# A change to a kernel

A Trainium2 kernel in raw Bass. Each change is traced through the code before it is run; then its result is given, and at the end why.

## The inputs

From the reference program:

~~~python
kernel_name = 'mk_dlrm_tower_d1_rec_r8_3c10ce'
~~~

The reference program's inputs, by name, type and shape:

~~~text
dense_ctx: float32 [2048, 16]
ids: int32 [2048, 39]
tbl_0: float32 [1000, 64]
tbl_1: float32 [12500, 64]
tbl_2: float32 [125000, 64]
tbl_3: float32 [12500, 64]
tbl_4: float32 [1000, 64]
tbl_5: float32 [1250, 64]
tbl_6: float32 [1250, 64]
tbl_7: float32 [125000, 64]
tbl_8: float32 [1250, 64]
tbl_9: float32 [12500, 64]
tbl_10: float32 [125000, 64]
tbl_11: float32 [1000, 64]
tbl_12: float32 [12500, 64]
tbl_13: float32 [12500, 64]
tbl_14: float32 [12500, 64]
tbl_15: float32 [1000, 64]
tbl_16: float32 [1250, 64]
tbl_17: float32 [1000, 64]
tbl_18: float32 [1000, 64]
tbl_19: float32 [12500, 64]
tbl_20: float32 [1000, 64]
tbl_21: float32 [1000, 64]
tbl_22: float32 [12500, 64]
tbl_23: float32 [1000, 64]
tbl_24: float32 [1000, 64]
tbl_25: float32 [1250, 64]
tbl_26: float32 [1000, 64]
tbl_27: float32 [1250, 64]
tbl_28: float32 [1000, 64]
tbl_29: float32 [1250, 64]
tbl_30: float32 [1000, 64]
tbl_31: float32 [1000, 64]
tbl_32: float32 [1000, 64]
tbl_33: float32 [1000, 64]
tbl_34: float32 [1250, 64]
tbl_35: float32 [1000, 64]
tbl_36: float32 [1000, 64]
tbl_37: float32 [1000, 64]
tbl_38: float32 [1000, 64]
W_top1: float32 [757, 512]
b_top1: float32 [512]
W_top2: float32 [512, 256]
b_top2: float32 [256]
W_top3: float32 [256, 1]
~~~

## The kernel

This version passes the check below. Lines that stand in the diff are not repeated here, as marked.

~~~python
import concourse.bass as bass
from concourse import mybir
from contextlib import ExitStack
VOCABS = [1000, 12500, 125000, 12500, 1000, 1250, 1250, 125000, 1250, 12500, 125000, 1000, 12500,
          12500, 12500, 1000, 1250, 1000, 1000, 12500, 1000, 1000, 12500, 1000, 1000, 1250, 1000,
          1250, 1000, 1250, 1000, 1000, 1000, 1000, 1250, 1000, 1000, 1000, 1000]
BATCH = 2048
DIM = 64
P = 128
NF = len(VOCABS)
NPAIR = NF * (NF - 1) // 2
NDENSE = 16
H1, H2 = 512, 256
R = 32
KINDS = [dict(vocab=1000, q=32, fpg=4), dict(vocab=1250, q=40, fpg=3)]
A_FIELDS = [f for f, v in enumerate(VOCABS) if v == 1000]
B_FIELDS = [f for f, v in enumerate(VOCABS) if v == 1250]
SMALL = A_FIELDS + B_FIELDS
NS = len(SMALL)
GROUPS = []
for fields, kind in ((A_FIELDS, KINDS[0]), (B_FIELDS, KINDS[1])):
    for first in range(0, len(fields), kind["fpg"]):
        n = min(kind["fpg"], len(fields) - first)
        GROUPS.append((kind["q"], n, len(fields) * 0 + first + (0 if kind is KINDS[0] else len(A_FIELDS)),
                       n * kind["q"]))
NG = len(GROUPS)
NGA = sum(g[0] == 32 for g in GROUPS)
MEDIUM = [f for f, v in enumerate(VOCABS) if v == 12500]
MR, MQ = 100, 125
DENSE_MEDIUM = MEDIUM[:1]
GATHERED = MEDIUM[1:] + [f for f, v in enumerate(VOCABS) if v == 125000]
NGAT = len(GATHERED)
ORDER = SMALL + DENSE_MEDIUM + GATHERED
NL = NS + 1
POS = {f: i for i, f in enumerate(ORDER)}
TILES = BATCH // P
# ... lines 37 to 48 stand in the diff
          c_field, c_part, c_pow2, c_onehot, c_select, c_ident, y_out):
    fp32, bf16, fp16, i32 = mybir.dt.float32, mybir.dt.bfloat16, mybir.dt.float16, mybir.dt.int32
    u32 = mybir.dt.uint32
    ALU = mybir.AluOpType
    ACT = mybir.ActivationFunctionType
    AX = mybir.AxisListType
    ctx = ExitStack()
    with ctx:
        def sb(name, shape, dt):
            return ctx.enter_context(nc.sbuf_tensor(name, shape, dt))
        def sem(name):
            return ctx.enter_context(nc.semaphore(name))
        ids_s = sb("ids_s", [P, TILES, NF], i32)
        ids_f = sb("ids_f", [NL, BATCH], i32)
# ... lines 63 to 69 stand in the diff
        mrows = sb("mrows", [MQ, MR * DIM], fp32)
        sums = sb("sums", [P, NG * R + MR], fp32)
# ... lines 72 to 87 stand in the diff
        s_parts = sb("s_parts", [SK, CHUNK], bf16)
        rowv = sb("rowv", [P, 2, CHUNK], fp32)
        z = sb("z", [P, KC - 1, CHUNK], fp32)
        zlast = sb("zlast", [LAST_K, BATCH], fp32)
        w1_s = sb("w1_s", [P, KC, H1], fp32)
        w2_s = sb("w2_s", [P, H1 // P, H2], fp32)
        w3_s = sb("w3_s", [P, H2 // P], fp32)
        b1_s = sb("b1_s", [P, H1 // P], fp32)
        b2_s = sb("b2_s", [P, H2 // P], fp32)
        h1_s = sb("h1_s", [P, H1 // P, CHUNK], fp32)
# ... lines 98 to 105 stand in the diff
        ld_part = sem("ld_part")
        ld_pow2 = sem("ld_pow2")
        ld_onehot = sem("ld_onehot")
        ld_select = sem("ld_select")
        ld_ident = sem("ld_ident")
        ld_rows = [sem(f"ld_rows{g}") for g in range(NG)]
        ld_mrows = [sem(f"ld_mrows{i}") for i in range(2)]
        ld_w = sem("ld_w")
        ld_dense = sem("ld_dense")
        quot_clear = sem("quot_clear")
        sums_clear = sem("sums_clear")
        prep = sem("prep")
        quot_ready = sem("quot_ready")
        bcast_ready = sem("bcast_ready")
        hot_ready = sem("hot_ready")
        mhot_ready = sem("mhot_ready")
        blocks_ready = sem("blocks_ready")
        looked_mm = sem("looked_mm")
# ... lines 124 to 135 stand in the diff
        cut_b_ready = sem("cut_b_ready")
        parts_ready = sem("parts_ready")
        select_ready = sem("select_ready")
        rowv_ready = sem("rowv_ready")
        z_ready = sem("z_ready")
        h1_ready = sem("h1_ready")
        h1_relu = sem("h1_relu")
        h2_ready = sem("h2_ready")
        h2_relu = sem("h2_relu")
        y_ready = sem("y_ready")
        y_copied = sem("y_copied")
# ... lines 147 to 153 stand in the diff
        def _(sp):
            nc.sync.sem_inc(y_stored, 16)
            sp.dma_start(ids_f[:, :], ids_field).then_inc(ld_ids, 16)
# ... lines 157 to 172 stand in the diff
        def _(pool):
            pool.wait_ge(ld_ids_s, 16)
            with nc.gpsimd.Fori(0, CHUNKS // SLOTS) as it:
                for s in range(SLOTS):
                    pool.wait_ge(grows_used[s], it + 1)
                    nc.gpsimd.tensor_copy(
                        index[:, s, :, :], ids_s[:, bass.ds(it * (SLOTS * TPC) + s * TPC, TPC), NL:NF]
                    ).then_inc(index_ready, 1)
                    pool.wait_ge(index_ready, s + 1)
                    for t in range(TPC):
                        for j in range(NGAT):
                            nc.gpsimd.indirect_dma_start(
                                out=grows[:, s, t, j, :], out_offset=None, in_=gathered[j],
                                in_offset=bass.IndirectOffsetOnAxis(ap=index[:, s, t, j:j + 1].bitcast(u32), axis=0),
                            ).then_inc(gathered_in[s], 16)
                nc.gpsimd.sem_clear(index_ready)
# ... lines 189 to 240 stand in the diff
            def link(ins):
                chain[0] += 1
                ins.then_inc(prep, 1)
                dve.wait_ge(prep, chain[0])
# ... lines 245 to 376 stand in the diff
                        pe.wait_ge(hot_ready, b * NG + 1)
                    elif g >= 7:
                        pe.wait_ge(hot_ready, b * NG + g - 5)
                    nc.tensor.matmul(ps[0:used, g % 7, :], onehot_w[:, g, 0:used], quot[:, bass.ds(b * 512, 512)],
                                     start=True, stop=True).then_inc(bcast_ready, 1)
                pe.wait_ge(mhot_ready, b + 1)
                nc.tensor.matmul(ps[0:MQ, 7, :], onehot_w[:, NG, 0:MQ], quot[:, bass.ds(b * 512, 512)],
                                 start=True, stop=True).then_inc(bcast_ready, 1)
# ... lines 385 to 457 stand in the diff
    import concourse.bacc as bacc
    from concourse.bass_utils import run_bass_kernel_spmd
    f32 = np.float32
    arrays = {}
    ids = np.ascontiguousarray(inputs["ids"])[:, ORDER]
    arrays["ids_sample"] = np.ascontiguousarray(ids.reshape(TILES, P, NF).transpose(1, 0, 2))
    arrays["ids_field"] = np.ascontiguousarray(ids[:, :NL].T)
    def filled(f, rows):
        table = np.asarray(inputs[f"tbl_{f}"])
        return np.concatenate([table, table[:rows - table.shape[0]]]).reshape(-1, R * DIM)
    arrays["rows_a"] = np.concatenate([filled(f, 32 * R) for f in A_FIELDS]).reshape(NGA, P, R * DIM)
    arrays["rows_b"] = np.concatenate([filled(f, 40 * R) for f in B_FIELDS])
    arrays["medium"] = np.asarray(inputs[f"tbl_{DENSE_MEDIUM[0]}"]).reshape(MQ, MR * DIM)
    for j, f in enumerate(GATHERED):
        arrays[f"gathered_{j}"] = np.asarray(inputs[f"tbl_{f}"])
    arrays["dense_t"] = np.ascontiguousarray(np.asarray(inputs["dense_ctx"]).T)
    arrays["w1"] = np.asarray(inputs["W_top1"])
    arrays["b1"] = np.ascontiguousarray(np.asarray(inputs["b_top1"]).reshape(H1 // P, P).T)
    arrays["w2"] = np.asarray(inputs["W_top2"])
    arrays["b2"] = np.ascontiguousarray(np.asarray(inputs["b_top2"]).reshape(H2 // P, P).T)
    arrays["w3"] = np.ascontiguousarray(np.asarray(inputs["W_top3"]).reshape(H2 // P, P).T)
    c_field = np.zeros((NL, 2), f32)
    c_field[:, 0], c_field[:, 1] = (R - 1) / 2, 1 / R
    c_field[NS:, 0], c_field[NS:, 1] = (MR - 1) / 2, 1 / MR
    part = np.arange(P)
    c_part = np.zeros((P, 12), f32)
    c_part[:, 0] = part
    for k in range(4):
        c_part[:, 1 + k] = part // 32 == k
    for k in range(3):
# ... lines 488 to 501 stand in the diff
    for n, (i, j) in enumerate(zip(rows, cols)):
        c_select[:, POS[i], 0, n] = 1
        c_select[:, POS[j], 1, n] = 1
    arrays["c_field"], arrays["c_part"], arrays["c_pow2"], arrays["c_onehot"] = c_field, c_part, c_pow2, c_onehot
    arrays["c_select"] = c_select.reshape(SK, 2, KC * P).astype(ml_dtypes.bfloat16)
    arrays["c_ident"] = np.eye(P, dtype=f32)
    nc = bacc.Bacc("TRN2", target_bir_lowering=False, num_devices=1)
    ap = {n: nc.dram_tensor(n, a.shape, mybir.dt.from_np(a.dtype), kind="ExternalInput").ap() for n, a in arrays.items()}
    y = nc.dram_tensor("y_out", (1, BATCH), mybir.dt.float32, kind="ExternalOutput").ap()
    tower(nc, ap["ids_sample"], ap["ids_field"], ap["rows_a"], ap["rows_b"], ap["medium"],
          [ap[f"gathered_{j}"] for j in range(NGAT)], ap["dense_t"], ap["w1"], ap["b1"], ap["w2"], ap["b2"],
          ap["w3"], ap["c_field"], ap["c_part"], ap["c_pow2"], ap["c_onehot"], ap["c_select"], ap["c_ident"], y)
    r = run_bass_kernel_spmd(nc, [arrays], core_ids=[0])
    return r.results[0]["y_out"].reshape(BATCH, 1)
~~~

## The check

Each version is built for the chip and then run in the instruction-level simulator with its race detector on. The run must end, and the outputs must be finite and agree with the reference within bounds. A version can fail by a data race, a semaphore race, a deadlock, NaN or inf, wrong values, a read of memory that it has not written, or a refusal by the build. The simulator fills memory that was never written with NaN and refuses most reads of bytes that still belong to an earlier tile.

## Change 1, to the kernel above

~~~diff
--- before.py
+++ after.py
@@ -37,12 +37,13 @@
 CHUNK = 256
 TPC = CHUNK // P
 CHUNKS = BATCH // CHUNK
-SLOTS = 4
+SLOTS = 2
 RING = 4
 KC = (NPAIR + NDENSE + P - 1) // P
 LAST_PAIRS = NPAIR - (KC - 1) * P
 LAST_K = LAST_PAIRS + NDENSE
 PARTS = 3
+QK = 32 + NS
 SK = PARTS * NF
 ROUND = 12582912.0
 def tower(nc, ids_sample, ids_field, rows_a, rows_b, medium, gathered, dense_t, w1, b1, w2, b2, w3,
@@ -63,7 +64,7 @@
         field_c = sb("field_c", [NL, 2], fp32)
         part_c = sb("part_c", [P, 12], fp32)
         pow2 = sb("pow2", [P, 7], i32)
-        onehot_w = sb("onehot_w", [65, NG + 1, P], fp16)
+        onehot_w = sb("onehot_w", [QK, NG + 1, P], fp16)
         select_w = sb("select_w", [SK, 2, KC * P], bf16)
         ident = sb("ident", [P, P], fp32)
         rows = sb("rows", [P, RING, R * DIM], fp32)
@@ -72,16 +73,16 @@
         rest = sb("rest", [P, NG * R + MR], fp32)
         sum_parts = sb("sum_parts", [P, PARTS, NG * R + MR], bf16)
         blocks = sb("blocks", [P, PARTS, NG, P], bf16)
-        quot = sb("quot", [65, BATCH], fp16)
+        quot = sb("quot", [QK, BATCH], fp16)
         hot = sb("hot", [P, NG + 1, BATCH], bf16)
         mquot = sb("mquot", [P, 2, TILES], fp32)
         mlow = sb("mlow", [P, TILES], i32)
-        bits = sb("bits", [P, 2, 2, NS, 5], i32)
-        mbits = sb("mbits", [P, 2, 2, 7], i32)
-        looked = sb("looked", [P, TILES, NL], fp32)
+        bits = sb("bits", [P, NS, 5], i32)
+        mbits = sb("mbits", [P, 7], i32)
         index = sb("index", [P, SLOTS, TPC, NGAT], i32)
         grows = sb("grows", [P, SLOTS, TPC, NGAT, DIM], fp32)
         s_all = sb("s_all", [P, TPC, PARTS, NF], fp32)
+        gsums = sb("gsums", [P, TPC, NGAT], fp32)
         cut_a = sb("cut_a", [SK, CHUNK], bf16)
         rest_a = sb("rest_a", [SK, CHUNK], fp32)
         cut_b = sb("cut_b", [SK, CHUNK], bf16)
@@ -98,8 +99,10 @@
         h2_s = sb("h2_s", [P, H2 // P, CHUNK], fp32)
         y_s = sb("y_s", [1, CHUNK], fp32)
         ps = ctx.enter_context(nc.psum_tensor("ps", [P, 8, 512], fp32))
-        X = [ps[:, 4 * s:4 * s + 4, :].rearrange("p (t b) n -> p t (b n)", t=2) for s in range(2)]
-        B_ROW, B_COL, B_SUM, B_H2 = 4, 5, 6, 7
+        X = ps[:, 0:2, :].rearrange("p b n -> p (b n)")
+        B_H1, B_ROW, B_COL, B_SUM, B_H2 = 2, 4, 5, 6, 7
+        def h1_ps(m):
+            return ps[:, B_H1 + m // 2, m % 2 * CHUNK:(m % 2 + 1) * CHUNK]
         ld_ids = sem("ld_ids")
         ld_ids_s = sem("ld_ids_s")
         ld_field = sem("ld_field")
@@ -124,12 +127,12 @@
         bits_ready = sem("bits_ready")
         small_step = sem("small_step")
         medium_step = sem("medium_step")
-        looked_ready = [sem(f"looked_ready{u}") for u in range(2)]
+        picked = sem("picked")
         index_ready = sem("index_ready")
         gathered_in = [sem(f"gathered_in{s}") for s in range(SLOTS)]
         grows_used = [sem(f"grows_used{s}") for s in range(SLOTS)]
         rows_used = sem("rows_used")
-        s_ready = sem("s_ready")
+        sums_in = sem("sums_in")
         st_ready = sem("st_ready")
         cut_a_ready = sem("cut_a_ready")
         rest_a_ready = sem("rest_a_ready")
@@ -147,7 +150,7 @@
         y_stored = sem("y_stored")
         NW = 7
         QB = BATCH // 512
-        PAIRS = TILES // 2
+        M1, M2 = H1 // P, H2 // P
         NZ = (KC + 1) // 2
         block = ctx.enter_context(nc.Block())
         @block.sync
@@ -157,16 +160,33 @@
             sp.dma_start(field_c[:, :], c_field).then_inc(ld_field, 16)
             sp.dma_start(onehot_w[:, :, :], c_onehot).then_inc(ld_onehot, 16)
             sp.dma_start(part_c[:, :], c_part).then_inc(ld_part, 16)
-            for g, (q, n, first, used) in enumerate(GROUPS):
-                src = rows_a[g, :, :] if q == 32 else rows_b[(first - len(A_FIELDS)) * q:(first - len(A_FIELDS) + n) * q, :]
+            def load_group(g):
+                q, n, first, used = GROUPS[g]
+                at = (first - len(A_FIELDS)) * q
+                src = rows_a[g, :, :] if g < NGA else rows_b[at:at + used, :]
                 if g >= RING:
                     sp.wait_ge(rows_used, g - RING + 1)
                 sp.dma_start(rows[0:used, g % RING, :], src).then_inc(ld_rows[g], 16)
+            for g in range(RING):
+                load_group(g)
             half = MR // 2 * DIM
             for i in range(2):
-                sp.dma_start(mrows[:, i * half:(i + 1) * half], medium[:, i * half:(i + 1) * half]).then_inc(ld_mrows[i], 16)
+                sp.dma_start(mrows[:, i * half:(i + 1) * half],
+                             medium[:, i * half:(i + 1) * half]).then_inc(ld_mrows[i], 16)
+            for g in range(RING, NG):
+                load_group(g)
+            sp.dma_start(ident[:, :], c_ident).then_inc(ld_ident, 16)
+            sp.dma_start(select_w[:, :, :], c_select).then_inc(ld_select, 16)
+            sp.dma_start(zlast[LAST_PAIRS:LAST_K, :], dense_t).then_inc(ld_w, 16)
+            sp.dma_start(b1_s[:, :], b1).then_inc(ld_w, 16)
+            sp.dma_start(b2_s[:, :], b2).then_inc(ld_w, 16)
+            sp.dma_start(w3_s[:, :], w3).then_inc(ld_w, 16)
+            sp.dma_start(w1_s[:, 0:KC - 1, :],
+                         w1[0:(KC - 1) * P, :].rearrange("(c p) n -> p c n", p=P)).then_inc(ld_w, 16)
+            sp.dma_start(w1_s[0:LAST_K, KC - 1, :], w1[(KC - 1) * P:NPAIR + NDENSE, :]).then_inc(ld_w, 16)
+            sp.dma_start(w2_s[:, :, :], w2.rearrange("(c p) n -> p c n", p=P)).then_inc(ld_w, 16)
             with nc.sync.Fori(0, CHUNKS) as c:
-                sp.wait_ge(y_copied, c + 2)
+                sp.wait_ge(y_copied, c + 1)
                 sp.dma_start(y_out[:, bass.ds(c * CHUNK, CHUNK)], y_s[:, :]).then_inc(y_stored, 16)
             sp.wait_ge(y_stored, 16 * CHUNKS + 16)
         @block.gpsimd
@@ -189,52 +209,52 @@
         @block.scalar
         def _(act):
             nc.scalar.sem_inc(hot_ready, 1)
-            nc.scalar.sem_inc(y_copied, 1)
             act.dma_start(ids_s[:, :, :], ids_sample).then_inc(ld_ids_s, 16)
             act.dma_start(pow2[:, :], c_pow2).then_inc(ld_pow2, 16)
-            act.dma_start(ident[:, :], c_ident).then_inc(ld_ident, 16)
-            act.dma_start(select_w[:, :, :], c_select).then_inc(ld_select, 16)
-            act.dma_start(w1_s[:, 0:KC - 1, :], w1[0:(KC - 1) * P, :].rearrange("(c p) n -> p c n", p=P)).then_inc(ld_w, 16)
-            act.dma_start(w1_s[0:LAST_K, KC - 1, :], w1[(KC - 1) * P:NPAIR + NDENSE, :]).then_inc(ld_w, 16)
-            act.dma_start(w2_s[:, :, :], w2.rearrange("(c p) n -> p c n", p=P)).then_inc(ld_w, 16)
-            act.dma_start(w3_s[:, :], w3).then_inc(ld_w, 16)
-            act.dma_start(b1_s[:, :], b1).then_inc(ld_w, 16)
-            act.dma_start(b2_s[:, :], b2).then_inc(ld_w, 16)
-            act.dma_start(zlast[LAST_PAIRS:LAST_K, :], dense_t).then_inc(ld_w, 16)
+            act.wait_ge(ld_part, 16)
             with nc.scalar.Fori(0, QB) as b:
                 for g, (q, n, first, used) in enumerate(GROUPS):
                     act.wait_ge(bcast_ready, b * (NG + 1) + g + 1)
-                    nc.scalar.activation(hot[0:used, g, bass.ds(b * 512, 512)], ps[0:used, g % 7, :],
-                                         ACT.Relu).then_inc(hot_ready, 1)
+                    nc.scalar.activation(hot[0:used, g, bass.ds(b * 512, 512)], ps[0:used, g % 7, :], ACT.Relu,
+                                         bias=part_c[0:used, 10:11] if g < NGA else part_c[0:used, 11:12]
+                                         ).then_inc(hot_ready, 1)
             act.wait_ge(ld_w, 16 * NW)
-            with nc.scalar.Fori(0, CHUNKS) as c:
-                act.wait_ge(st_ready, c + 2)
+            def cut(c):
+                act.wait_ge(st_ready, c + 1)
                 nc.scalar.activation(cut_a[:, :], ps[0:SK, B_SUM, 0:CHUNK], ACT.Copy).then_inc(cut_a_ready, 1)
                 act.wait_ge(rest_a_ready, c + 1)
                 nc.scalar.activation(cut_b[:, :], rest_a[:, :], ACT.Copy).then_inc(cut_b_ready, 1)
-                for k in range(NZ):
-                    act.wait_ge(select_ready, c * NZ + k + 1)
-                    if k > 0:
-                        act.wait_ge(z_ready, c * NZ + k)
-                    if k < NZ - 1:
-                        nc.scalar.activation(rowv[:, :, :], ps[:, B_ROW, :].rearrange("p (a n) -> p a n", a=2),
-                                             ACT.Copy).then_inc(rowv_ready, 2)
-                    else:
-                        nc.scalar.activation(rowv[:, 0, :], ps[:, B_ROW, 0:CHUNK], ACT.Copy).then_inc(rowv_ready, 1)
-                        nc.scalar.activation(rowv[0:LAST_PAIRS, 1, :], ps[0:LAST_PAIRS, B_ROW, CHUNK:],
-                                             ACT.Copy).then_inc(rowv_ready, 1)
-                for m in range(H1 // P):
-                    act.wait_ge(h1_ready, c * (H1 // P) + m + 1)
-                    nc.scalar.activation(h1_s[:, m, :], ps[:, m, 0:CHUNK], ACT.Relu,
-                                         bias=b1_s[:, m:m + 1]).then_inc(h1_relu, 1)
-                for m in range(H2 // P):
-                    act.wait_ge(h2_ready, c * (H2 // P) + m + 1)
-                    nc.scalar.activation(h2_s[:, m, :], ps[:, B_H2 if m == 0 else B_COL, 0:CHUNK], ACT.Relu,
+            def row_factor(c, k):
+                act.wait_ge(select_ready, c * NZ + k + 1)
+                if k < NZ - 1:
+                    nc.scalar.activation(rowv[:, :, :], ps[:, B_ROW, :].rearrange("p (a n) -> p a n", a=2),
+                                         ACT.Copy).then_inc(rowv_ready, 1)
+                else:
+                    nc.scalar.activation(rowv[:, 0, :], ps[:, B_ROW, 0:CHUNK], ACT.Copy)
+                    nc.scalar.activation(rowv[0:LAST_PAIRS, 1, :], ps[0:LAST_PAIRS, B_ROW, CHUNK:],
+                                         ACT.Copy).then_inc(rowv_ready, 1)
+            def layers(c, last):
+                row_factor(c, 1)
+                row_factor(c, 2)
+                for m in range(M1):
+                    act.wait_ge(h1_ready, c * M1 + m + 1)
+                    nc.scalar.activation(h1_s[:, m, :], h1_ps(m), ACT.Relu, bias=b1_s[:, m:m + 1]).then_inc(h1_relu, 1)
+                if not last:
+                    cut(c + 1)
+                for m in range(M2):
+                    act.wait_ge(h2_ready, c * M2 + m + 1)
+                    nc.scalar.activation(h2_s[:, m, :], ps[:, B_H2, m * CHUNK:(m + 1) * CHUNK], ACT.Relu,
                                          bias=b2_s[:, m:m + 1]).then_inc(h2_relu, 1)
+                if not last:
+                    row_factor(c + 1, 0)
                 act.wait_ge(y_ready, c + 1)
                 act.wait_ge(y_stored, (c + 1) * 16)
-                nc.scalar.activation(y_s[:, :], ps[0:1, B_ROW, 0:CHUNK],
-                                     ACT.Copy).then_inc(y_copied, 1)
+                nc.scalar.activation(y_s[:, :], ps[0:1, B_SUM, CHUNK:2 * CHUNK], ACT.Copy).then_inc(y_copied, 1)
+            cut(0)
+            row_factor(0, 0)
+            with nc.scalar.Fori(0, CHUNKS - 1) as c:
+                layers(c, False)
+            layers(CHUNKS - 1, True)
         @block.vector
         def _(dve):
             chain = [0]
@@ -245,132 +265,144 @@
             nc.vector.sem_inc(mhot_ready, 1)
             for s in range(SLOTS):
                 nc.vector.sem_inc(grows_used[s], 1)
-            for u in range(2):
-                nc.vector.sem_inc(looked_ready[u], 1)
             nc.vector.memset(quot[:, :].bitcast(fp32), 0.0).then_inc(quot_clear, 1)
             nc.vector.memset(sums[:, :], 0.0).then_inc(sums_clear, 1)
             dve.wait_ge(quot_clear, 1)
-            nc.vector.memset(quot[64:65, :], 1.0).then_inc(quot_ready, 1)
             dve.wait_ge(ld_ids, 16)
             dve.wait_ge(ld_field, 16)
             link(nc.vector.tensor_scalar(ids_f[:, :].bitcast(fp32), ids_f[:, :], field_c[:, 0:1], field_c[:, 1:2],
                                          ALU.subtract, ALU.mult))
             link(nc.vector.tensor_scalar(quot[0:NL, :], ids_f[:, :].bitcast(fp32), ROUND, ROUND, ALU.add, ALU.subtract))
             nc.vector.tensor_tensor(quot[32:32 + NS, :], quot[0:NS, :], quot[0:NS, :], ALU.mult).then_inc(quot_ready, 1)
+            dve.wait_ge(ld_part, 16)
+            def one_hot_medium(b):
+                dve.wait_ge(bcast_ready, (b + 1) * (NG + 1))
+                nc.vector.tensor_scalar(hot[0:MQ, NG, b * 512:(b + 1) * 512], ps[0:MQ, 7, :], part_c[0:MQ, 0:1],
+                                        None, ALU.is_equal).then_inc(mhot_ready, 1)
+            def sum_group(g):
+                used = GROUPS[g][3]
+                dve.wait_ge(ld_rows[g], 16)
+                nc.vector.tensor_reduce(sums[0:used, g * R:(g + 1) * R],
+                                        rows[0:used, g % RING, :].rearrange("p (r d) -> p r d", d=DIM), AX.X,
+                                        ALU.add).then_inc(rows_used, 1)
+            dve.wait_ge(sums_clear, 1)
+            for g in range(RING):
+                sum_group(g)
+                if g:
+                    one_hot_medium(g - 1)
             dve.wait_ge(ld_ids_s, 16)
             mid = ids_s[:, :, NS]
             link(nc.vector.tensor_scalar(mquot[:, 0, :], mid, (MR - 1) / 2, 1.0 / MR, ALU.subtract, ALU.mult))
             link(nc.vector.tensor_scalar(mquot[:, 1, :], mquot[:, 0, :], ROUND, ROUND, ALU.add, ALU.subtract))
             link(nc.vector.scalar_tensor_tensor(out=mlow[:, :], in0=mquot[:, 1, :], scalar=-float(MR), in1=mid,
                                                 op0=ALU.mult, op1=ALU.add))
-            dve.wait_ge(ld_part, 16)
-            def one_hot_medium(b):
-                dve.wait_ge(bcast_ready, (b + 1) * (NG + 1))
-                nc.vector.tensor_scalar(hot[0:MQ, NG, b * 512:(b + 1) * 512], ps[0:MQ, 7, :], part_c[0:MQ, 0:1],
-                                        None, ALU.is_equal).then_inc(mhot_ready, 1)
-            dve.wait_ge(sums_clear, 1)
-            for g, (q, n, first, used) in enumerate(GROUPS):
-                dve.wait_ge(ld_rows[g], 16)
-                ins = nc.vector.tensor_reduce(sums[0:used, g * R:(g + 1) * R],
-                                              rows[0:used, g % RING, :].rearrange("p (r d) -> p r d", d=DIM), AX.X, ALU.add).then_inc(rows_used, 1)
-                if g % 2:
-                    one_hot_medium(g // 2)
             for i in range(2):
                 dve.wait_ge(ld_mrows[i], 16)
                 h = MR // 2
-                ins = nc.vector.tensor_reduce(
+                nc.vector.tensor_reduce(
                     sums[0:MQ, NG * R + i * h:NG * R + (i + 1) * h],
-                    mrows[:, i * h * DIM:(i + 1) * h * DIM].rearrange("p (r d) -> p r d", d=DIM), AX.X, ALU.add)
-            link(ins)
+                    mrows[:, i * h * DIM:(i + 1) * h * DIM].rearrange("p (r d) -> p r d", d=DIM), AX.X,
+                    ALU.add)
+            for g in range(RING, NG):
+                sum_group(g)
+                if g == RING:
+                    one_hot_medium(3)
+            dve.wait_ge(rows_used, NG)
             link(nc.vector.tensor_copy(sum_parts[:, 0, :], sums[:, :]))
             link(nc.vector.tensor_tensor(rest[:, :], sums[:, :], sum_parts[:, 0, :], ALU.subtract))
             link(nc.vector.tensor_copy(sum_parts[:, 1, :], rest[:, :]))
             link(nc.vector.tensor_tensor(sum_parts[:, 2, :], rest[:, :], sum_parts[:, 1, :], ALU.subtract))
             small = sum_parts[:, :, 0:NG * R].rearrange("p a (g r) -> p a g r", r=R)
             for f in range(4):
-                ins = nc.vector.tensor_scalar(blocks[:, :, 0:NGA, f * R:(f + 1) * R], small[:, :, 0:NGA, :],
-                                              part_c[:, 1 + f:2 + f], None, ALU.mult)
+                nc.vector.tensor_scalar(blocks[:, :, 0:NGA, f * R:(f + 1) * R], small[:, :, 0:NGA, :],
+                                        part_c[:, 1 + f:2 + f], None, ALU.mult)
             for f in range(3):
                 ins = nc.vector.tensor_scalar(blocks[:, :, NGA:NG, f * R:(f + 1) * R], small[:, :, NGA:NG, :],
                                               part_c[:, 5 + f:6 + f], None, ALU.mult)
             ins.then_inc(blocks_ready, 1)
             dve.wait_ge(ld_pow2, 16)
-            with nc.vector.Fori(0, PAIRS // 2) as i:
-                for u in range(2):
-                    nc.vector.tensor_tensor(
-                        bits[:, u, :, :, :],
-                        ids_s[:, bass.ds(i * 4 + 2 * u, 2), 0:NS].unsqueeze(3).broadcast_to([P, 2, NS, 5]),
-                        pow2[:, 0:5].unsqueeze(1).unsqueeze(1).broadcast_to([P, 2, NS, 5]),
-                        ALU.bitwise_and).then_inc(bits_ready, 1)
-                    dve.wait_ge(looked_mm, i * 2 + u + 1)
-                    nc.vector.tensor_tensor(
-                        mbits[:, u, :, :],
-                        mlow[:, bass.ds(i * 4 + 2 * u, 2)].unsqueeze(2).broadcast_to([P, 2, 7]),
-                        pow2[:, :].unsqueeze(1).broadcast_to([P, 2, 7]),
-                        ALU.bitwise_and).then_inc(bits_ready, 1)
-                    dve.wait_ge(bits_ready, 2 * u + 2)
-                    x = X[u][:, :, 0:NS * R].rearrange("p t (f r) -> p t f r", r=R)
-                    xm = X[u][:, :, NS * R:NS * R + MR]
-                    for step in range(7):
-                        k = 64 >> step
-                        n = min(k, MR - k)
+            x_small = X[:, 0:NS * R].rearrange("p (f r) -> p f r", r=R)
+            x_mid = X[:, NS * R:NS * R + MR]
+            def pick(c, t):
+                tile = c * TPC + t
+                nc.vector.tensor_tensor(
+                    bits[:, :, :], ids_s[:, bass.ds(tile, 1), 0:NS].rearrange("p t f -> p (t f)").unsqueeze(2).broadcast_to([P, NS, 5]),
+                    pow2[:, 0:5].unsqueeze(1).broadcast_to([P, NS, 5]), ALU.bitwise_and).then_inc(bits_ready, 1)
+                dve.wait_ge(looked_mm, tile + 1)
+                nc.vector.tensor_tensor(mbits[:, :], mlow[:, bass.ds(tile, 1)].broadcast_to([P, 7]), pow2[:, :],
+                                        ALU.bitwise_and).then_inc(bits_ready, 1)
+                dve.wait_ge(bits_ready, 2)
+                for step in range(7):
+                    k = 64 >> step
+                    n = min(k, MR - k)
+                    if step > 0:
+                        dve.wait_ge(medium_step, step)
+                    nc.vector.copy_predicated(x_mid[:, 0:n], mbits[:, 6 - step:7 - step].broadcast_to([P, n]),
+                                              x_mid[:, k:k + n]).then_inc(medium_step, 1)
+                    if step < 5:
+                        k = 16 >> step
                         if step > 0:
-                            dve.wait_ge(medium_step, u * 7 + step)
+                            dve.wait_ge(small_step, step)
                         nc.vector.copy_predicated(
-                            xm[:, :, 0:n], mbits[:, u, :, 6 - step:7 - step].broadcast_to([P, 2, n]),
-                            xm[:, :, k:k + n]).then_inc(medium_step, 1)
-                        if step < 5:
-                            k = 16 >> step
-                            if step > 0:
-                                dve.wait_ge(small_step, u * 5 + step)
-                            nc.vector.copy_predicated(
-                                x[:, :, :, 0:k], bits[:, u, :, :, 4 - step:5 - step].broadcast_to([P, 2, NS, k]),
-                                x[:, :, :, k:2 * k]).then_inc(small_step, 1)
-                    dve.wait_ge(small_step, u * 5 + 5)
-                    nc.vector.tensor_copy(looked[:, bass.ds(i * 4 + 2 * u, 2), 0:NS],
-                                          x[:, :, :, 0]).then_inc(looked_ready[u], 1)
-                    dve.wait_ge(medium_step, u * 7 + 7)
-                    nc.vector.tensor_copy(looked[:, bass.ds(i * 4 + 2 * u, 2), NS:NL],
-                                          xm[:, :, 0:1]).then_inc(looked_ready[u], 1)
+                            x_small[:, :, 0:k], bits[:, :, 4 - step:5 - step].broadcast_to([P, NS, k]),
+                            x_small[:, :, k:2 * k]).then_inc(small_step, 1)
+                dve.wait_ge(small_step, 5)
+                nc.vector.tensor_copy(s_all[:, t, :, 0:NS], x_small[:, :, 0].unsqueeze(1).broadcast_to([P, PARTS, NS]))
+                dve.wait_ge(medium_step, 7)
+                nc.vector.tensor_copy(s_all[:, t, :, NS:NL], x_mid[:, 0:1].unsqueeze(1).broadcast_to([P, PARTS, 1])).then_inc(picked, 1)
                 for step_sem in (bits_ready, small_step, medium_step):
                     nc.vector.sem_clear(step_sem)
-            for u in range(2):
-                dve.wait_ge(looked_ready[u], PAIRS + 1)
-            with nc.vector.Fori(0, CHUNKS // SLOTS) as it:
+            def sum_gathered(s, it):
+                dve.wait_ge(gathered_in[s], (it + 1) * (16 * TPC * NGAT))
+                nc.vector.tensor_reduce(gsums[:, :, :], grows[:, s, :, :, :], AX.X,
+                                        ALU.add).then_inc(grows_used[s], 1)
+                dve.wait_ge(grows_used[s], it + 2)
+                nc.vector.tensor_copy(s_all[:, :, :, NL:NF],
+                                      gsums[:, :, :].unsqueeze(2).broadcast_to([P, TPC, PARTS, NGAT])
+                                      ).then_inc(sums_in, 1)
+            def cut(c):
+                dve.wait_ge(cut_a_ready, c + 1)
+                nc.vector.scalar_tensor_tensor(out=rest_a[:, :], in0=cut_a[:, :], scalar=part_c[0:SK, 8:9],
+                                               in1=ps[0:SK, B_SUM, 0:CHUNK], op0=ALU.mult,
+                                               op1=ALU.add).then_inc(rest_a_ready, 1)
+                dve.wait_ge(cut_b_ready, c + 1)
+                nc.vector.scalar_tensor_tensor(out=s_parts[:, :], in0=cut_b[:, :], scalar=part_c[0:SK, 9:10],
+                                               in1=rest_a[:, :], op0=ALU.mult, op1=ALU.add).then_inc(parts_ready, 1)
+            def products(c, k):
+                dve.wait_ge(rowv_ready, c * NZ + k + 1)
+                if k < NZ - 1:
+                    nc.vector.tensor_tensor(z[:, 2 * k:2 * k + 2, :], rowv[:, :, :],
+                                            ps[:, B_COL, :].rearrange("p (a n) -> p a n", a=2),
+                                            ALU.mult).then_inc(z_ready, 1)
+                else:
+                    nc.vector.tensor_tensor(z[:, 2 * k, :], rowv[:, 0, :], ps[:, B_COL, 0:CHUNK], ALU.mult)
+                    nc.vector.tensor_tensor(zlast[0:LAST_PAIRS, bass.ds(c * CHUNK, CHUNK)], rowv[0:LAST_PAIRS, 1, :],
+                                            ps[0:LAST_PAIRS, B_COL, CHUNK:], ALU.mult).then_inc(z_ready, 1)
+            def step(c, s_next, it_next):
+                products(c, 1)
+                if s_next is not None:
+                    pick(c + 1, 0)
+                products(c, 2)
+                if s_next is not None:
+                    pick(c + 1, 1)
+                    sum_gathered(s_next, it_next)
+                    cut(c + 1)
+                    products(c + 1, 0)
+            pick(0, 0)
+            pick(0, 1)
+            sum_gathered(0, 0)
+            cut(0)
+            dve.wait_ge(ld_w, 16 * NW)
+            products(0, 0)
+            with nc.vector.Fori(0, CHUNKS // SLOTS - 1) as it:
                 for s in range(SLOTS):
-                    c = it * SLOTS + s
-                    dve.wait_ge(gathered_in[s], (it + 1) * (16 * TPC * NGAT))
-                    dve.wait_ge(st_ready, c + 1)
-                    nc.vector.tensor_reduce(s_all[:, :, 0, NL:NF], grows[:, s, :, :, :], AX.X, ALU.add).then_inc(grows_used[s], 1)
-                    ins = nc.vector.tensor_copy(s_all[:, :, 0, 0:NL], looked[:, bass.ds(it * (SLOTS * TPC) + s * TPC, TPC), :])
-                    ins.then_inc(s_ready, 1)
-                    dve.wait_ge(s_ready, c * 3 + 1)
-                    dve.wait_ge(grows_used[s], it + 2)
-                    for a in (1, 2):
-                        nc.vector.tensor_copy(s_all[:, :, a, :], s_all[:, :, 0, :]).then_inc(s_ready, 1)
-                    dve.wait_ge(cut_a_ready, c + 1)
-                    nc.vector.scalar_tensor_tensor(out=rest_a[:, :], in0=cut_a[:, :], scalar=part_c[0:SK, 8:9],
-                                                   in1=ps[0:SK, B_SUM, 0:CHUNK], op0=ALU.mult,
-                                                   op1=ALU.add).then_inc(rest_a_ready, 1)
-                    dve.wait_ge(cut_b_ready, c + 1)
-                    nc.vector.scalar_tensor_tensor(out=s_parts[:, :], in0=cut_b[:, :], scalar=part_c[0:SK, 9:10],
-                                                   in1=rest_a[:, :], op0=ALU.mult, op1=ALU.add).then_inc(parts_ready, 1)
-                    for k in range(NZ):
-                        dve.wait_ge(rowv_ready, (c * NZ + k + 1) * 2)
-                        if k < NZ - 1:
-                            nc.vector.tensor_tensor(z[:, 2 * k:2 * k + 2, :], rowv[:, :, :],
-                                                    ps[:, B_COL, :].rearrange("p (a n) -> p a n", a=2),
-                                                    ALU.mult).then_inc(z_ready, 1)
-                        else:
-                            nc.vector.tensor_tensor(z[:, 2 * k, :], rowv[:, 0, :], ps[:, B_COL, 0:CHUNK], ALU.mult)
-                            nc.vector.tensor_tensor(zlast[0:LAST_PAIRS, bass.ds(c * CHUNK, CHUNK)],
-                                                    rowv[0:LAST_PAIRS, 1, :], ps[0:LAST_PAIRS, B_COL, CHUNK:],
-                                                    ALU.mult).then_inc(z_ready, 1)
+                    step(it * SLOTS + s, (s + 1) % SLOTS, it + (s + 1) // SLOTS)
+            step(CHUNKS - 2, SLOTS - 1, CHUNKS // SLOTS - 1)
+            step(CHUNKS - 1, None, None)
         @block.tensor
         def _(pe):
-            nc.tensor.sem_inc(st_ready, 1)
             pe.wait_ge(ld_onehot, 16)
-            pe.wait_ge(quot_ready, 2)
+            pe.wait_ge(quot_ready, 1)
             with nc.tensor.Fori(0, QB) as b:
                 for g, (q, n, first, used) in enumerate(GROUPS):
                     if g == 0:
@@ -385,73 +417,91 @@
             pe.wait_ge(blocks_ready, 1)
             pe.wait_ge(hot_ready, QB * NG + 1)
             pe.wait_ge(mhot_ready, QB + 1)
-            with nc.tensor.Fori(0, PAIRS // 2) as i:
-                for u in range(2):
-                    pe.wait_ge(looked_ready[u], i * 2 + 1)
-                    for t in range(2):
-                        at = i * (4 * P) + (2 * u + t) * P
-                        for g, (q, n, first, used) in enumerate(GROUPS):
-                            for a in range(PARTS):
-                                nc.tensor.matmul(X[u][:, t, first * R:(first + n) * R],
-                                                 hot[0:used, g, bass.ds(at, P)], blocks[0:used, a, g, 0:n * R],
-                                                 start=a == 0, stop=a == PARTS - 1)
-                        for a in range(PARTS):
-                            ins = nc.tensor.matmul(X[u][:, t, NS * R:NS * R + MR], hot[0:MQ, NG, bass.ds(at, P)],
-                                                   sum_parts[0:MQ, a, NG * R:], start=a == 0, stop=a == PARTS - 1)
-                    ins.then_inc(looked_mm, 1)
-            for u in range(2):
-                pe.wait_ge(looked_ready[u], PAIRS + 1)
-            pe.wait_ge(ld_ident, 16)
-            pe.wait_ge(ld_select, 16)
-            pe.wait_ge(ld_w, 16 * NW)
-            with nc.tensor.Fori(0, CHUNKS) as c:
-                pe.wait_ge(s_ready, (c + 1) * 3)
+            def look_up(c, t):
+                tile = c * TPC + t
+                at = tile * P
+                for g, (q, n, first, used) in enumerate(GROUPS):
+                    for a in range(PARTS):
+                        nc.tensor.matmul(X[:, first * R:(first + n) * R], hot[0:used, g, bass.ds(at, P)],
+                                         blocks[0:used, a, g, 0:n * R], start=a == 0, stop=a == PARTS - 1)
+                for a in range(PARTS):
+                    ins = nc.tensor.matmul(X[:, NS * R:NS * R + MR], hot[0:MQ, NG, bass.ds(at, P)],
+                                           sum_parts[0:MQ, a, NG * R:], start=a == 0, stop=a == PARTS - 1)
+                ins.then_inc(looked_mm, 1)
+            def transpose_sums(c):
+                pe.wait_ge(picked, (c + 1) * TPC)
+                pe.wait_ge(sums_in, c + 1)
                 for t in range(TPC):
                     ins = nc.tensor.matmul(ps[0:SK, B_SUM, t * P:(t + 1) * P],
                                            s_all[:, t, :, :].rearrange("p a f -> p (a f)"), ident[:, :],
                                            start=True, stop=True)
                 ins.then_inc(st_ready, 1)
-                pe.wait_ge(parts_ready, c + 1)
-                def select(k):
-                    if k == 0:
-                        pe.wait_ge(y_copied, c + 1)
-                    else:
-                        pe.wait_ge(z_ready, c * NZ + k)
-                    for side, bank in ((0, B_ROW), (1, B_COL)):
-                        for a in range(2):
-                            kc = 2 * k + a
-                            m = P if kc < KC - 1 else LAST_PAIRS
-                            ins = nc.tensor.matmul(ps[0:m, bank, a * CHUNK:(a + 1) * CHUNK],
-                                                   select_w[:, side, kc * P:kc * P + m], s_parts[:, :],
-                                                   start=True, stop=True)
-                    ins.then_inc(select_ready, 1)
-                select(0)
-                for k in range(NZ):
-                    if k + 1 < NZ:
-                        select(k + 1)
-                    pe.wait_ge(z_ready, c * NZ + k + 1)
+            def select(c, k):
+                if k == 0:
+                    pe.wait_ge(parts_ready, c + 1)
+                else:
+                    pe.wait_ge(z_ready, c * NZ + k)
+                for side, bank in ((0, B_ROW), (1, B_COL)):
                     for a in range(2):
                         kc = 2 * k + a
-                        for m in range(H1 // P):
-                            if kc < KC - 1:
-                                ins = nc.tensor.matmul(ps[:, m, 0:CHUNK], w1_s[:, kc, m * P:(m + 1) * P], z[:, kc, :],
-                                                       start=kc == 0, stop=False)
-                            else:
-                                nc.tensor.matmul(ps[:, m, 0:CHUNK], w1_s[0:LAST_K, kc, m * P:(m + 1) * P],
-                                                 zlast[:, bass.ds(c * CHUNK, CHUNK)],
-                                                 start=False, stop=True).then_inc(h1_ready, 1)
-                for m in range(H2 // P):
-                    for k in range(H1 // P):
+                        m = P if kc < KC - 1 else LAST_PAIRS
+                        ins = nc.tensor.matmul(ps[0:m, bank, a * CHUNK:(a + 1) * CHUNK],
+                                               select_w[:, side, kc * P:kc * P + m], s_parts[:, :],
+                                               start=True, stop=True)
+                ins.then_inc(select_ready, 1)
+            def layer1(c, k):
+                pe.wait_ge(z_ready, c * NZ + k + 1)
+                for kc in (2 * k, 2 * k + 1):
+                    for m in range(M1):
+                        if kc < KC - 1:
+                            nc.tensor.matmul(h1_ps(m), w1_s[:, kc, m * P:(m + 1) * P], z[:, kc, :],
+                                             start=kc == 0 and m % 2 == 0, stop=False, skip_group_check=True)
+                        else:
+                            nc.tensor.matmul(h1_ps(m), w1_s[0:LAST_K, kc, m * P:(m + 1) * P],
+                                             zlast[:, bass.ds(c * CHUNK, CHUNK)], start=False, stop=True,
+                                             skip_group_check=True).then_inc(h1_ready, 1)
+            def layer2(c):
+                for m in range(M2):
+                    for k in range(M1):
                         if m == 0:
-                            pe.wait_ge(h1_relu, c * (H1 // P) + k + 1)
-                        ins = nc.tensor.matmul(ps[:, B_H2 if m == 0 else B_COL, 0:CHUNK], w2_s[:, k, m * P:(m + 1) * P],
-                                               h1_s[:, k, :], start=k == 0, stop=k == H1 // P - 1)
+                            pe.wait_ge(h1_relu, c * M1 + k + 1)
+                        ins = nc.tensor.matmul(ps[:, B_H2, m * CHUNK:(m + 1) * CHUNK], w2_s[:, k, m * P:(m + 1) * P],
+                                               h1_s[:, k, :], start=k == 0, stop=k == M1 - 1)
                     ins.then_inc(h2_ready, 1)
-                for k in range(H2 // P):
-                    pe.wait_ge(h2_relu, c * (H2 // P) + k + 1)
-                    ins = nc.tensor.matmul(ps[0:1, B_ROW, 0:CHUNK], w3_s[:, k:k + 1], h2_s[:, k, :],
-                                           start=k == 0, stop=k == H2 // P - 1)
+            def layer3(c):
+                for k in range(M2):
+                    pe.wait_ge(h2_relu, c * M2 + k + 1)
+                    ins = nc.tensor.matmul(ps[0:1, B_SUM, CHUNK:2 * CHUNK], w3_s[:, k:k + 1], h2_s[:, k, :],
+                                           start=k == 0, stop=k == M2 - 1)
                 ins.then_inc(y_ready, 1)
+            def step(c, last):
+                select(c, 1)
+                layer1(c, 0)
+                if not last:
+                    look_up(c + 1, 0)
+                select(c, 2)
+                layer1(c, 1)
+                if not last:
+                    pe.wait_ge(picked, (c + 1) * TPC + 1)
+                    look_up(c + 1, 1)
+                layer1(c, 2)
+                if not last:
+                    transpose_sums(c + 1)
+                layer2(c)
+                if not last:
+                    select(c + 1, 0)
+                layer3(c)
+            look_up(0, 0)
+            pe.wait_ge(picked, 1)
+            look_up(0, 1)
+            pe.wait_ge(ld_ident, 16)
+            transpose_sums(0)
+            pe.wait_ge(ld_select, 16)
+            select(0, 0)
+            pe.wait_ge(ld_w, 16 * NW)
+            with nc.tensor.Fori(0, CHUNKS - 1) as c:
+                step(c, False)
+            step(CHUNKS - 1, True)
 def kernel(**inputs):
     import numpy as np
     import ml_dtypes
@@ -488,14 +538,15 @@
         c_part[:, 5 + k] = part // 40 == k
     c_part[:, 8] = -1.0 * (part >= NF)
     c_part[:, 9] = -1.0 * (part >= 2 * NF)
+    c_part[:, 10] = 1 - (part % 32) ** 2
+    c_part[:, 11] = 1 - (part % 40) ** 2
     c_pow2 = np.tile(2 ** np.arange(7, dtype=np.int32), (P, 1)).astype(np.int32)
-    c_onehot = np.zeros((65, NG + 1, P), np.float16)
+    c_onehot = np.zeros((QK, NG + 1, P), np.float16)
     for g, (q, n, first, used) in enumerate(GROUPS):
         for p in range(used):
             h = p % q
             c_onehot[first + p // q, g, p] = 2 * h
             c_onehot[32 + first + p // q, g, p] = -1
-            c_onehot[64, g, p] = 1 - h * h
     c_onehot[NS, NG, :] = 1
     c_select = np.zeros((PARTS, NF, 2, KC * P), f32)
     rows, cols = np.triu_indices(NF, k=1)
~~~

### Trace

1. The hunks, in order.
- Constants: SLOTS 4→2; QK = 32+NS.
- Buffers: onehot_w and quot take QK partitions; bits and mbits lose their double buffering; looked is dropped; gsums is added.
- PSUM: X becomes banks 0-1. `h1_ps(m)` is half a bank in bank 2 or 3. Layer 2 uses both halves of bank 7, and y moves to the upper half of bank 6.
- Semaphores: looked_ready and s_ready become picked and sums_in.
- SP: weight loads move here, rows load as 4, then mrows, then the rest; the y_copied wait becomes c+1.
- ACT: one-hot bias from part_c columns 10/11; software-pipelined cut, row_factor, layers.
- DVE: reordered sums; pick, sum_gathered, cut, products, step.
- PE: look_up, transpose_sums, select, layer1-3, pipelined.
- Host: part_c columns 10/11; the row 64 constant is removed.

2. Sizes. The vocab list gives 20 fields of 1000, 8 of 1250, 8 of 12500 and 3 of 125000. So NS=28, NL=29, NGA=5, NG=8, NGAT=10, NPAIR=741, KC=6, LAST_PAIRS=101, LAST_K=117, NZ=3, QK=60. The highest onehot row is 32+27=59, which is in bounds.

3. Does the one-hot still come out right? The matmul gives 2hq−q², and the bias adds 1−h², so Relu(1−(q−h)²) results. Here q is at most 39, and q²=1521 is exact in fp16. part_c has 12 columns, and ACT has `act.wait_ge(ld_part, 16)` first. Rows 29-31 of quot are zero from the memset, ordered by quot_clear. quot_ready now gets one increment and PE waits for 1. This holds.

4. Loading. SP issues groups 0-3, mrows, then groups 4-7 gated by `rows_used, g - RING + 1`. DVE sums groups 0-3 with one_hot_medium(0..2), then mrows, then groups 4-7. one_hot_medium(3) needs 36 bcast increments; PE needs mhot_ready 4 for that, which medium(2) supplies on top of the seed. ld_w receives zlast, b1, b2, w3, two w1 loads and w2: 7 increments of 16, matching NW=7. `dve.wait_ge(rows_used, NG)` needs the increment of `sum_group(7)`, a reduction that lies after the mrows reductions in the DVE queue, which is strict FIFO; the passing kernel likewise put its wait on the last reduction alone.

5. Gather slots. Pool runs `it` 0..3 with s 0..1. Each slot gains 16·2·10=320 per trip, and DVE waits (it+1)·320. grows_used starts at 1, so reduction `it` raises it to it+2, exactly DVE's wait before reading gsums. DVE's loop covers c=0..5, loading (slot 1, it) and then (slot 0, it+1); `step(CHUNKS - 2, SLOTS - 1, CHUNKS // SLOTS - 1)` takes slot 1, it 3. All eight chunks are summed once.

6. pick. bits_ready reaches 2, small_step 5, medium_step 7; each is waited at its final value before `sem_clear`, so no increment is outstanding. Could look_up overwrite X early? look_up(c+1,1) waits picked (c+1)·2+1; look_up(c+1,0) follows transpose_sums(c), which waited (c+1)·2. Look-up groups end at column 512 and restart there, so none crosses a bank; the medium part is 896-996.

7. s_all reuse. pick(c+1,0) writes slot 0 after DVE's cut(c), which needs cut_a_ready, hence st_ready, hence completed transposes. The gsums rewrite is ordered by the same path.

8. Row and column factors. select(c,k) for k>0 waits z_ready 3c+k; for k=0, layer1(c-1,2) already waited 3(c-1)+3 on the same queue. The last row_factor's first activation carries no increment, but ACT is strict FIFO and the second one carries it. z[0:2] of c+1 is written after select(c+1,0), which lies behind layer1(c,2); TensorE matmuls complete in program order.

9. Is there a cycle? In a middle trip c=3: PE select(3,1), look_up(4,0), select(3,2); ACT makes rowv for both; DVE products(3,1), pick(4,0), products(3,2), pick(4,1); PE layer1(3,2), transposes; ACT h1 relus, cut(4); DVE cut(4); PE layer2, then select(4,0); ACT h2 relus; PE layer3. Every wait points to work already issued. The last trip, step(7), omits the next-chunk halves on all three engines. y_stored is seeded with 16, so `(c + 1) * 16` and SP's `c + 1` agree. No cycle.

10. Bank 6. Layer3(c) writes columns 256-511 after h2_relu, which ACT issues after cut(c+1), by which time rest_a_ready shows DVE's read of that bank is done. The y copy precedes row_factor(c+1,1), and so precedes transpose_sums(c+2). Ordered.

11. Accumulation in h1. `start=kc == 0 and m % 2 == 0`: m=0 clears bank 2's bits and sets columns 0-255; m=1 finds its bits clear and overwrites. Banks 2 and 3 follow the first-matmul-only idiom that the Trainium skill's PSUM page gives. Values are right.

12. Can ACT touch bank 2 while PE still writes it? At kc=5, each `nc.tensor.matmul(h1_ps(m), ... stop=True ...).then_inc(h1_ready, 1)` increments per m. For c=0, m=0 raises h1_ready to 1 and PE goes straight to m=1, in `ps[:, 2, 256:512]`, with no wait between. ACT has `act.wait_ge(h1_ready, c * M1 + m + 1)` = 1 and reads `ps[:, 2, 0:256]`. Same bank, all four quadrants, two engines, and no semaphore orders the read of m=0 against the write of m=1. The PSUM page of the Trainium skill says this raises a collision even at disjoint columns, and asks for guarding by bank × quadrant. Earlier, each m had its own bank (`ps[:, m, 0:CHUNK]`).

13. Does something else hold PE or ACT? After m=0, PE's next instructions are m=1, 2, 3; its next wait is in transpose_sums. ACT has finished row_factor(0,2) and is waiting right there. Overlap is expected. m=2 and m=3 in bank 3 repeat it.

14. Layer 2 has the same shape: `ins.then_inc(h2_ready, 1)` after m=0, then PE writes bank 7 columns 256-511 for m=1 while ACT reads columns 0-255. Earlier m=1 went to B_COL, a different bank.

15. Weighing. Bytes, counts, clears and waits close everywhere else. The unordered pair is PE's write of h1_ps(1) and ACT's read of h1_ps(0) in bank 2, met first in chunk 0, then again for bank 3 and bank 7. No value would be wrong byte for byte, so a detector looking only at overlapping bytes would let the version through; one that looks at banks would stop it. The forecast is a PSUM bank conflict, with real doubt on that point.

Verdict before the run: it fails with a data race (chance of passing: 42 in 100).

### Result

The version failed with a data race.

~~~text
PsumBankConflict: PSUM bank conflict (core 0): Activation READ(ps) and the earlier PE WRITE(ps) both use PSUM bank 2, partitions 0-31, and nothing orders them: the earlier instruction is PE instruction #180 and engine Activation is only synchronized with PE instructions through #179.
Prior Instruction I-1272 :  PE Matmult out=[dt.float32@ps_set+1280:[[4096, 128], [1, 256]]] in=[dt.float32@zlast_set:R[PE_tmp_1269][[2048, 117], [1, 256]], dt.float32@w1_s_set+2688:[[3072, 117], [1, 128]]] start_tensor_calc=False stop_tensor_calc=True tile_size=(128, 128) tile_position=(0, 0)  update:S[h1_ready]++1
Current Instruction I-378 : ACT Activation wait:S[h1_ready]>=R[Activation_tmp_375] out=[dt.float32@h1_s_set:[[1024, 128], [1, 256]]] in=[dt.float32@ps_set+1024:[[4096, 128], [1, 256]], dt.float32@b1_s_set:[[4, 128], [1, 1]], 1, 0] func=ActivationFunctionType.Relu  update:S[h1_relu]++1
~~~

## Trying a fix

Step 12 found this fault: I-1272, PE #180, writes ps+1280, `h1_ps(1)`; I-378 on Activation reads ps+1024, `h1_ps(0)`, synchronized only through #179. A repair must make ACT wait for both halves of a bank; step 14's bank 7 needs the same.

~~~diff
--- before.py
+++ after.py
@@ -238,10 +238,10 @@
                 row_factor(c, 2)
                 for m in range(M1):
-                    act.wait_ge(h1_ready, c * M1 + m + 1)
+                    act.wait_ge(h1_ready, c * M1 + (m // 2 + 1) * 2)
                     nc.scalar.activation(h1_s[:, m, :], h1_ps(m), ACT.Relu, bias=b1_s[:, m:m + 1]).then_inc(h1_relu, 1)
                 if not last:
                     cut(c + 1)
                 for m in range(M2):
-                    act.wait_ge(h2_ready, c * M2 + m + 1)
+                    act.wait_ge(h2_ready, (c + 1) * M2)
                     nc.scalar.activation(h2_s[:, m, :], ps[:, B_H2, m * CHUNK:(m + 1) * CHUNK], ACT.Relu,
                                          bias=b2_s[:, m:m + 1]).then_inc(h2_relu, 1)
~~~

ACT now reads banks 2 and 3 after two and four h1 increments, and bank 7 after both h2 increments. PE issues those matmuls without needing an ACT result from the same bank, so no cycle arises. Rewrites of these banks already follow the h1_relu and h2_relu waits. The remaining risk is a fault in a later part of the pipeline that this stop hid; the traced bank orders for 0, 1 and 4 to 6 make that less likely. Chance of passing: 83 in 100.

The patched version passed the check.

The pass confirms that waiting for both halves of a bank closes the h1 fault, which the first run reported. Bank 7's hunk was not tested alone, and the patched version was not run on a chip. The patch cures the fault. It gives up reading a half while its neighbour is written, the very overlap at fault. Separate banks would need a new layout: all 8 are in use. The sentence before the run that a repair must make ACT wait for both halves is too strict: PE could instead wait for ACT's read of the first half before it writes the second.

## Why change 1 failed

The deciding rule is that two engines' accesses to one PSUM bank × quadrant need an order even at disjoint columns. The message states it as a bank conflict, and the Trainium skill's PSUM page agrees. It measured TensorE writes against ScalarE reads: colliding runs ended with status 1004, and the reads were mostly wrong.

Before the change, each m of layer 1 had its own bank through `ps[:, m, 0:CHUNK]`, and layer 2 used `B_H2` and `B_COL`. A chip meets the fault when the two accesses overlap in time.

The trace in hindsight. The forecast was right, at 42 in 100 for a pass, and step 12 decided it. Step 15 is false for the chip where it says "No value would be wrong byte for byte": colliding readers mostly get wrong data, even at disjoint columns. The recounted figures hold: 39 fields, NG=8, NGAT=10, 36 bcast increments, 320 per gather slot, medium columns 896-996. The result settles step 15's doubt: this detector tracks banks, not only overlapping bytes. Step 13's bank 3 pair and step 14's bank 7 pair were never reported by a run; the patched version orders them too, by waiting for all four h1_ready increments and both h2_ready increments of a chunk.

To carry over. When a change puts two matmul outputs into one PSUM bank, check that any two accesses from different engines to the same bank × quadrant are ordered, one way or the other, whichever columns they name. An increment on the write of the reader's own columns does not order the read against a later write to other columns of that bank.
